# A change to a kernel

A Trainium2 kernel in raw Bass. Each change is traced through the code before it is run; then its result is given, and at the end why.

## The inputs

From the reference program:

~~~python
kernel_name = 'mk_vit_tower_d1_tok_img1024_r4_b50127'
~~~

The reference program's inputs, by name, type and shape:

~~~text
x: float32 [64, 3, 96, 96]
L0_tok_W: float32 [256, 768]
L0_tok_b: float32 [256]
L0_tok_class_token: float32 [1, 1, 256]
L0_tok_pos_embedding: float32 [1, 37, 256]
L0_attn_Wq: float32 [256, 256]
L0_attn_bq: float32 [256]
L0_attn_Wk: float32 [256, 256]
L0_attn_bk: float32 [256]
L0_attn_Wv: float32 [256, 256]
L0_attn_bv: float32 [256]
L0_attn_Wo: float32 [256, 256]
L0_attn_bo: float32 [256]
L0_attn_R: float32 [16, 16]
L0_ffn_rms_w: float32 [256]
L0_ffn_gate_w: float32 [8, 256]
L0_ffn_W1: float32 [8, 256, 1024]
L0_ffn_b1: float32 [8, 1024]
L0_ffn_W2: float32 [8, 1024, 256]
L0_ffn_b2: float32 [8, 256]
~~~

## The kernel

This version passes the check below. Parts that the changes do not touch are left out, as marked.

~~~python
from contextlib import ExitStack
import concourse.bass as bass
from concourse import mybir
F32 = mybir.dt.float32
F32R = mybir.dt.float32r
I32 = mybir.dt.int32
ALU = mybir.AluOpType
ACT = mybir.ActivationFunctionType
AX = mybir.AxisListType
P = 128
IMGS, N = 64, 37
T = IMGS * N
NT = -(-T // P)
D = 256
KD = D // P
PIX = 768
KP = PIX // P
# ... lines 18 to 22 left out
NE, FF = 8, 1024
KF = FF // P
NS = (T + NE * (P - 1)) // P
LN_EPS, RMS_EPS, Z_EPS = 1e-5, 1e-6, 1e-8
KB = 1024
def pipeline(eng, n, skew, body, first=None, by=2):
    lo = first or (skew + 1 + by) // by * by
    hi = n // by * by
    for i in range(lo):
        body(i, i % by)
    with eng.Fori(lo // by, hi // by) as j:
        for u in range(by):
            body(by * j + u, u)
    for i in range(hi, n + skew):
        body(i, i % by)
def inside(i, n):
    return not isinstance(i, int) or 0 <= i < n
def after(eng, sem, count):
# ... lines 41 to 47 stand in the diff
        def at(name, shape, dt, offset):
            return nc.alloc_sbuf_tensor_at(name, shape, dt, offset=offset)
        def sem(name):
            return ctx.enter_context(nc.semaphore(name))
        arena_bytes = 212832
        base = -(-nc.sbuf_base // 32) * 32
        ctx.enter_context(nc.sbuf_tensor("arena", [P, arena_bytes // 4], F32))
        class Region:
            def __init__(self, start, end):
                self.at, self.end = start, end
            def put(self, name, shape, dt):
                size = 4
                for s in shape[1:]:
                    size *= s
                size = -(-size // 32) * 32
                t = at(name, shape, dt, base + self.at)
                self.at += size
                assert self.at <= self.end, (name, self.at, self.end)
                return t
        EB = 4 * (KD * FF + KF * D)
        wff = at("wff", [P, NE, KD * FF + KF * D], F32, base)
        WEMB = KP * D
        WQKV = 3 * KD * D
        top0 = NE * EB
        low = Region(0, 2 * EB)
        wemb_hi = low.put("wemb_hi", [P, KP, D], F32R)
        wemb_lo = low.put("wemb_lo", [P, KP, D], F32R)
        x_raw = [low.put(f"x_raw{p}", [P, KP + 1, P], F32) for p in range(2)]
# ... lines 76 to 84 left out
        w_raw = late1.put("w_raw", [P, WEMB + WQKV + KD * D], F32)
# ... lines 86 to 93 left out
        top = Region(top0, arena_bytes)
        cst = top.put("cst", [P, 5 * P + 2], F32)
        ident, mask = cst[:, 0:P], cst[:, P:2 * P]
        upper, ones = cst[:, 2 * P:3 * P], cst[:, 3 * P:4 * P]
        iota = cst[:, 4 * P:5 * P]
        valid = cst[:, 5 * P:5 * P + 1]
        id1 = top.put("id1", [P, NT], F32)
        small = top.put("small", [P, (3 + 1 + NE) * KD], F32)
        b_c = small[:, 0:3 * KD].rearrange("p (a k) -> p a k", k=KD)
        rms_c = small[:, 3 * KD:4 * KD]
# ... lines 104 to 110 stand in the diff
        bn = [top.put(f"bn{p}", [P, 6], F32) for p in range(2)]
        gidx = top.put("gidx", [P, NS], I32)
        sidx = top.put("sidx", [P, NS], I32)
        slot_score = top.put("slot_score", [P, NS], F32)
# ... lines 115 to 117 left out
        e_tile = top.put("e_tile", [P, NS], I32)
        t19_0 = top.put("t19_0", [P, NT], F32)
        t19_1 = top.put("t19_1", [P, NT], F32)
        t19_2 = top.put("t19_2", [P, NT], F32)
# ... lines 122 to 124 left out
        b1_bc = top.put("b1_bc", [P, NE, FF], F32)
        b2_bc = top.put("b2_bc", [P, NE, D], F32)
        work_start = top.at
# ... lines 128 to 151 left out
        oh = [work3.put(f"oh{p}", [P, KD, P], F32R) for p in range(4)]
        ol = [work3.put(f"ol{p}", [P, KD, P], F32R) for p in range(4)]
        work3b = Region(work.at, arena_bytes)
        g_tok = [work3b.put(f"g_tok{p}", [P, D], F32) for p in range(4)]
# ... lines 156 to 162 stand in the diff
        tot = rr.put("tot", [P, NE, NT], F32)
        mx = rr.put("mx", [P, NT], F32)
        t19 = [t19_0, t19_1, t19_2] + [rr.put(f"t19_{i}", [P, NT], F32) for i in range(3, 6)]
        slot_i = rr.put("slot_i", [P, NT], I32)
        st_i = rr.put("st_i", [P, NT], I32)
        sp_i = rr.put("sp_i", [P, NT], I32)
        t8 = [rr.put(f"t8_{i}", [P, NE], F32) for i in range(6)]
        t8i = rr.put("t8i", [P, NE], I32)
        t26 = [rr.put(f"t26_{i}", [P, NS], F32) for i in range(3)]
        cmp26 = rr.put("cmp26", [P, NS, NE], F32)
# ... lines 173 to 208 stand in the diff
        CST = 16 * 5
# ... lines 210 to 233 stand in the diff
            with sp.Fori(1, NT // 2) as j:
                load_x(2 * j, 0)
                load_x(2 * j + 1, 1)
            load_x(NT - 1, (NT - 1) % 2)
            def load_expert(e, done):
                sp.dma_start(wff[:, e, 0:KD * FF].rearrange("p (k f) -> p k f", k=KD),
                             W1[e].rearrange("(k p) f -> p k f", p=P)).then_inc(done, 16)
                sp.dma_start(wff[:, e, KD * FF:].rearrange("p (k d) -> p k d", k=KF),
                             W2[e].rearrange("(k p) d -> p k d", p=P)).then_inc(done, 16)
            sp.wait_ge(S.xn_lo_ready, NT)
            load_expert(0, S.wff_in)
            load_expert(1, S.wff_in)
            sp.wait_ge(S.out_ready, NG)
            for e in range(2, 5):
                load_expert(e, S.wff_in)
# ... lines 249 to 259 stand in the diff
            sp.dma_start(b2_bc[:], b2[None].broadcast_to([P, NE, D])).then_inc(S.bias_in, 16)
        @block.gpsimd
        def _(pool):
            nc.gpsimd.memset(rbd_raw[:], 0.0).then_inc(S.rbd_zero, 1)
            for p in range(2):
                nc.gpsimd.memset(kp[p][:, :, :, N:], 0.0).then_inc(S.zeroed, 1)
# ... lines 266 to 278 stand in the diff
                    after(pool, S.emb_mm if h else S.emb_half, i - 1)
                    ks = slice(h * HB, h * HB + HB)
                    nc.gpsimd.tensor_tensor(x_lo[p][:, ks, :], x_raw[p][:, ks, :], x_hi[p][:, ks, :].bitcast(F32),
                                            ALU.subtract).then_inc(S.x_lo_ready, 1)
            pipeline(pool, NT, 0, body)
            pool.wait_ge(S.xn_lo_ready, NT)
            nc.gpsimd.memset(outT[:, :, T:], 0.0).then_inc(S.tail_zero, 1)
            def low_out(i, p):
                settle(pool, S.oh_ready, i + 1, S.cst_in, CST)
                after(pool, S.wo_mm, i - 3)
# ... lines 289 to 305 stand in the diff
                pool.wait_ge(S.gi_ready, t + 1)
                nc.gpsimd.tensor_tensor(spare[:], spare[:], spare[:], ALU.add)
                nc.gpsimd.indirect_dma_start(
# ... lines 309 to 314 stand in the diff
                pool.wait_ge(S.si_ready, t + 1)
                nc.gpsimd.tensor_tensor(spare[:], spare[:], spare[:], ALU.add)
                nc.gpsimd.indirect_dma_start(
                    out_rows, bass.IndirectOffsetOnAxis(ap=si[p][:, 0:1], axis=0), o_sb[p][:], None,
                    bounds_check=T - 1, oob_is_err=False).then_inc(o_saved[p], 16)
            def body4(t, p):
                if inside(t, NS):
                    gather(t, p)
                if inside(t - 3, NS):
                    scatter(t - 3, 1 - p)
            pipeline(pool, NS, 3, body4)
            pool.wait_ge(S.o_saved0, 16 * (NS // 2))
# ... lines 327 to 335 stand in the diff
                    for h in range(2):
# ... lines 337 to 342 stand in the diff
                    nc.scalar.activation(std[:, p:p + 1], mvt[p][:, 1:2], ACT.Sqrt,
                                         bias=eps_ln[:, 0:1]).then_inc(S.std_ready, 1)
                j = i - 3
                if inside(j, NT):
                    act.wait_ge(S.xhat_T, j + 1)
# ... lines 348 to 354 stand in the diff
                    nc.scalar.mul(r_hi[:], rbd_raw[:], 0.25).then_inc(S.w_hi, 1)
            pipeline(act, NT, 3, body)
            def proj(g, mm, pair, hi, hi_ready, sq, sq_ready, bias_row, free):
                act.wait_ge(mm, g + 1)
# ... lines 359 to 367 left out
            def pairs(g, js):
                for j in js:
                    act.wait_ge(S.pair_T, 4 * g + j + 1)
                    after(act, S.kv_mm, 4 * g + j - 1)
                    nc.scalar.copy(kv_t[j % 2][:], bk(6 + j % 2)).then_inc(S.pair_ready, 1)
            def attend(i, p):
# ... lines 374 to 385 left out
                if inside(g, NG):
                    act.wait_ge(S.fq_mm, g + 1)
                    after(act, S.o_mm, g - 1)
                    nc.scalar.activation(qp[p][:], bank[0][:, :, 0:GC], ACT.Exp).then_inc(S.qp_ready, 1)
# ... lines 390 to 394 left out
            def high_out(i, p):
                if inside(i, NT):
                    after(act, S.wo_mm, i - 3)
                    nc.scalar.copy(oh[p][:], outT[:, :, bass.ds(i * P, P)]).then_inc(S.oh_ready, 1)
                j = i - 2
                if inside(j, NT):
                    act.wait_ge(S.h2_bn, j + 1)
                    nc.scalar.copy(h_tok[:, bass.ds(j, 1), :].rearrange("p a d -> p (a d)"),
                                   bk((p + 2) % 4)[:, 0:D]).then_inc(S.h2_kept, 1)
            act.wait_ge(S.out_ready, NG)
            act.wait_ge(S.tail_zero, 1)
            pipeline(act, NT, 2, high_out, 4, 4)
            act.wait_ge(S.mv_ready, NT)
# ... lines 408 to 444 stand in the diff
                                ALU.add).then_inc(S.tab_sum, 1)
            dve.wait_ge(S.tab_sum, 2)
            dve.wait_ge(S.tab_done, 1)
            V.tensor_copy(tab[0:N, :], tab_raw[0:N, :])
            V.tensor_copy(tab_tmp[64:64 + N, :], tab_raw[64:64 + N, :]).then_inc(S.tab_hi, 1)
            dve.wait_ge(S.tab_hi, 1)
            V.tensor_tensor(tab[64:64 + N, :], tab_raw[64:64 + N, :], tab_tmp[64:64 + N, :].bitcast(F32),
# ... lines 452 to 457 stand in the diff
                    dve.wait_ge(S.emb_mm, j + 1)
                    V.tensor_copy(h_tok[:, bass.ds(j, 1), :].rearrange("p a d -> p (a d)"),
                                  bk(1 - p)[:, 0:D]).then_inc(S.h_ready, 1)
                    V.bn_stats(bn[1 - p][:], bk(1 - p)[:, 0:D]).then_inc(S.bn_done, 1)
# ... lines 462 to 464 left out
                if inside(j, NT):
                    dve.wait_ge(S.std_ready, j + 1)
                    V.reciprocal(rstd[:, p:p + 1], std[:, p:p + 1]).then_inc(S.rstd_ready, 1)
# ... lines 468 to 470 left out
                    V.tensor_scalar(xhat[p][:], h_tok[:, bass.ds(j, 1), :].rearrange("p a d -> p (a d)"),
                                    mvt[p][:, 0:1], rstd[:, p:p + 1],
                                    ALU.subtract, ALU.mult).then_inc(S.xhat_ready, 1)
# ... lines 474 to 496 left out
            def low_part(g, pair, bias_row, hi, hi_ready, other, lo, lo_ready, free):
# ... lines 498 to 500 left out
                for m in range(KD):
                    ins = V.scalar_tensor_tensor(lo[:, m, :], bank[pair][:, m, 0:GC], b_c[:, bias_row, m:m + 1],
                                                 hi[:, m, :].bitcast(F32), ALU.add, ALU.subtract)
                ins.then_inc(lo_ready, 1)
            def mask_kv(g, p, half_i):
                dve.wait_ge(S.kv_mm, 4 * g + 2 * half_i + 2)
                after(dve, S.o_mm, g)
                for u in range(2):
                    ins = V.tensor_tensor(kv_sb[:, half_i, u, :].rearrange("p (a c) -> p a c", a=4),
# ... lines 510 to 512 left out
            def attend(i, p):
# ... lines 514 to 528 left out
                if inside(h, NG):
# ... lines 530 to 532 left out
                    V.tensor_tensor(outT[:, :, bass.ds(h * GC, GC)], bank[2][:, :, 0:GC], s_sb[:],
                                    ALU.mult).then_inc(S.out_ready, 1)
            pipeline(dve, NG, 1, attend, 2)
            def stats(i, p):
                dve.wait_ge(S.wo_mm, i + 1)
                V.bn_stats(bn[p % 2][:], bk(p)[:, 0:D]).then_inc(S.h2_bn, 1)
                settle(dve, S.h2_bn, i + 1, S.cst_in, CST)
                V.bn_aggr(mvt[p % 2][:], bn[p % 2][:]).then_inc(S.h2_mv, 1)
                dve.wait_ge(S.h2_mv, i + 1)
                V.tensor_copy(mv[:, bass.ds(i, 1), :].rearrange("p a s -> p (a s)"), mvt[p % 2][:]).then_inc(S.mv_ready, 1)
            pipeline(dve, NT, 0, stats, by=4)
            steps = [0]
            def step(ins, name=None):
                steps[0] += 1
                ins.then_inc(S.batch, 1)
                dve.wait_ge(S.batch, steps[0])
            dve.wait_ge(S.rt_act, 1)
            step(V.reciprocal(rstd[:], std[:]))
            step(V.tensor_tensor(t19[1][:], rstd[:], rstd[:], ALU.mult))
            V.tensor_tensor(t19[0][:], t19[1][:], mv[:, :, 1], ALU.mult).then_inc(S.rt_pe, 1)
# ... lines 553 to 669 stand in the diff
                return nc.tensor.matmul(o, lhsT, rhs, start=first, stop=last, skip_group_check=True)
            def mm3(o, w, x, first, last):
# ... lines 672 to 679 stand in the diff
                    after(pe, S.bn_done, i - 1)
# ... lines 681 to 690 stand in the diff
                    pe.wait_ge(S.xhat_ready, j + 1)
                    after(pe, S.xn_lo_ready, j - 1)
                    for k in range(KD):
                        ins = nc.tensor.transpose(bk(2 + p)[:, k * P:(k + 1) * P], xhat[p][:, k * P:(k + 1) * P], ident)
# ... lines 695 to 780 left out
            def wo(i, p):
# ... lines 782 to 785 left out
                pe.wait_ge(S.ol_ready, i + 1)
# ... lines 787 to 789 left out
                ins.then_inc(S.wo_mm, 1)
            pe.wait_ge(S.bo_ready, 1)
            pipeline(pe, NT, 0, wo, by=4)
            def gate_tile(i, p):
                if inside(i, NT):
                    pe.wait_ge(S.g_ready, i + 1)
                    after(pe, S.gT_ready, i - 1)
                    for k in range(KD):
                        ins = nc.tensor.transpose(bk(2 + p % 2)[:, k * P:(k + 1) * P], g_tok[p][:, k * P:(k + 1) * P], ident)
                    ins.then_inc(S.gT_mm, 1)
                j = i - 1
# ... lines 801 to 852 stand in the diff
                    pe.wait_ge(S.actT_a, t + 1)
# ... lines 854 to 864 stand in the diff
    from concourse.bass_utils import run_bass_kernel_spmd
    f = np.float32
    def blocks(w):
# ... lines 868 to 872 left out
    xin = np.zeros((NT, P, KP + 1, P), x.dtype)
# ... lines 874 to 881 left out
    w_all = np.concatenate([blocks(np.asarray(inputs[n]).T) for n in
# ... lines 883 to 885 left out
        np.eye(P, dtype=f), (head[:, None] == head[None, :]).astype(f),
        (np.arange(P)[:, None] < np.arange(P)[None, :]).astype(f), np.ones((P, P), f),
        np.tile(np.arange(P, dtype=f), (P, 1)),
# ... lines 889 to 891 left out
    small = np.concatenate([np.asarray(inputs[n]).reshape(KD, P).T for n in
# ... lines 893 to 908 left out
~~~

## The check

Each version is built for the chip and then run in the instruction-level simulator with its race detector on. The run must end, and the outputs must be finite and agree with the reference within bounds. A version can fail by a data race, a semaphore race, a deadlock, NaN or inf, wrong values, a read of memory that it has not written, or a refusal by the build. The simulator fills memory that was never written with NaN and refuses most reads of bytes that still belong to an earlier tile.

## Change 1, to the kernel above

~~~diff
--- before.py
+++ after.py
@@ -41,7 +41,8 @@
     if not isinstance(count, int) or count > 0:
         eng.wait_ge(sem, count)
 def settle(eng, sem, count, settled, value):
-    eng.wait_ge(settled, value)
+    if not isinstance(count, int):
+        eng.wait_ge(settled, value)
     eng.wait_ge(sem, count)
 def vit_kernel(nc, xin, w_all, Rm, tok_b, cls_tok, pos, small_d, bo, W1, b1, W2, b2, consts, ids, out):
     with ExitStack() as ctx:
@@ -104,7 +105,10 @@
         gate_sb = small[:, 4 * KD:].rearrange("p (k e) -> p k e", k=KD)
         eps_ln = top.put("eps_ln", [P, 1], F32)
         eps_z = top.put("eps_z", [P, 1], F32)
+        gate_rms = top.put("gate_rms", [P, KD, NE], F32)
+        unit = top.put("unit", [P, NE * NT], F32)
         mv = top.put("mv", [P, NT, 2], F32)
+        mr = top.put("mr", [P, NT, 2], F32)
         std = top.put("std", [P, NT], F32)
         rstd = top.put("rstd", [P, NT], F32)
         mvt = [top.put(f"mvt{p}", [P, 2], F32) for p in range(2)]
@@ -156,7 +160,6 @@
         gT = [work3b.put(f"gT{p}", [P, KD, P], F32) for p in range(2)]
         R = NE * NT
         rr = Region(h_start, bias_start)
-        logit = rr.put("logit", [P, NE, NT], F32)
         onehot = rr.put("onehot", [P, NE, NT], F32)
         rt1 = rr.put("rt1", [P, NE, NT], F32)
         rt2 = rr.put("rt2", [P, NE, NT], F32)
@@ -173,36 +176,37 @@
         st_hot = rr.put("st_hot", [P, NT, NS], F32)
         sc_hi = rr.put("sc_hi", [P, NT], F32R)
         payload = rr.put("payload", [P, NT, 3, NS], F32R)
-        sp_hot = [rr.put(f"sp_hot{p}", [P, P], F32R) for p in range(2)]
+        sp_hot = Region(work_start, arena_bytes).put("sp_hot", [P, NT, P], F32R)
         ffn_a, ffn_b = Region(h_start, bias_start), Region(work_start, arena_bytes)
         act_f = [ffn_a.put(f"act_f{p}", [P, FF], F32) for p in range(2)]
         actT = [ffn_a.put(f"actT{p}", [P, KF, P], F32) for p in range(2)]
         h2c = [ffn_a.put(f"h2c{p}", [P, D], F32) for p in range(2)]
         y_sb = ffn_a.put("y_sb", [P, D], F32)
-        row = [ffn_b.put(f"row{p}", [P, 2 * D], F32) for p in range(2)]
+        row = [ffn_b.put(f"row{p}", [P, D + 2], F32) for p in range(2)]
+        x_sb = [ffn_b.put(f"x_sb{p}", [P, D], F32) for p in range(2)]
         xT = [ffn_b.put(f"xT{p}", [P, KD, P], F32) for p in range(2)]
         o_sb = [ffn_b.put(f"o_sb{p}", [P, D], F32) for p in range(2)]
         bank = [ctx.enter_context(nc.psum_tensor(f"bank{i}", [P, 2, 512], F32)) for i in range(4)]
         def bk(i):
             return bank[i // 2][:, i % 2, :]
-        rows_d = nc.dram_tensor("rows_scratch", [NT * P, 2 * D], F32).ap()
+        rows_d = nc.dram_tensor("rows_scratch", [NT * P, D + 2], F32).ap()
         out_rows = out.rearrange("b n d -> (b n) d")
         s = {}
         for name in (
-            "w_in tab_in cst_in zeroed w_emb_hi w_emb_split w_hi w_split tab_sum tab_hi tab_lo tab_done blk_done rbd_zero r_in "
+            "w_in0 w_in1 w_rest_in tab_in cst_in zeroed w_emb_hi w_emb_lo w_hi w_split tab_sum tab_hi tab_lo tab_done blk_done rbd_zero r_in "
             "x_in0 x_in1 x_hi_ready x_lo_ready emb_half emb_mm h_ready bn_done var_ready std_ready rstd_ready xhat_ready "
             "xhat_T xn_hi_ready xn_lo_ready tail_zero bo_hi bo_ready "
             "v_mm q_mm k_mm v_ready q_hi_ready q_lo_ready sq_ready k_hi_ready k_lo_ready sk_ready fq_mm fk_mm "
             "qp_ready kp_ready pair_T pair_ready kv_mm kv_ready z_ready s_mm o_mm s_copied out_ready "
-            "oh_ready ol_ready wo_mm h2_bn h2_mv h2_kept mv_ready batch g_ready g_saved0 g_saved1 g_saved2 g_saved3 h2_saved gT_mm gT_ready logits_mm "
-            "rt rt_act rt_pe hot_ready hot_mm payload_ready table_mm tables "
+            "oh_ready ol_ready wo_mm h2_bn h2_mv h2_kept mv_ready batch mr_ready mr_saved g_ready h2_saved gate_done gT_mm gT_ready logits_mm "
+            "rt rt_act rt_pe st_hot_ready hot_ready hot_mm payload_ready payload_pool gather_table tables "
             "wff_in bias_in "
-            "gi_ready si_ready row_in0 row_in1 row_copied x_T xT_ready s1_mm pre_act act_ready act_T actT_a actT_b s2_mm y_ready o_ready "
+            "gi_ready si_ready row_in0 row_in1 x_ready row_copied x_T xT_ready s1_mm pre_act act_ready act_T actT_a actT_b s2_mm y_ready o_ready "
             "o_saved0 o_saved1"
         ).split():
             s[name] = sem(name)
         S = type("S", (), s)
-        x_in, g_saved = [S.x_in0, S.x_in1], [S.g_saved0, S.g_saved1, S.g_saved2, S.g_saved3]
+        x_in = [S.x_in0, S.x_in1]
         row_in, o_saved = [S.row_in0, S.row_in1], [S.o_saved0, S.o_saved1]
         block = ctx.enter_context(nc.Block())
         QC = WEMB + WQKV
@@ -210,24 +214,25 @@
         HB = KP // 2
         @block.sync
         def _(sp):
-            sp.dma_start(w_raw[:, 0:WEMB], w_all[:, 0:WEMB]).then_inc(S.w_in, 16)
+            def load_x(i, p):
+                after(sp, S.x_lo_ready, 2 * (i - 1))
+                sp.dma_start(x_raw[p][:], xin[bass.ds(i, 1)].rearrange("a p k t -> (a p) k t")
+                             if not isinstance(i, int) else xin[i]).then_inc(x_in[p], 16)
+            wh = HB * D
+            sp.dma_start(w_raw[:, 0:wh], w_all[:, 0:wh]).then_inc(S.w_in0, 16)
+            load_x(0, 0)
+            sp.dma_start(w_raw[:, wh:WEMB], w_all[:, wh:WEMB]).then_inc(S.w_in1, 16)
             for o in (0, 64):
                 sp.dma_start(tab_raw[o:o + N, :], pos[0]).then_inc(S.tab_in, 16)
                 sp.dma_start(tab_add[o:o + 1, :], cls_tok[0]).then_inc(S.tab_in, 16)
                 sp.dma_start(tab_add[o + 1:o + N, :], tok_b[None, :].broadcast_to([N - 1, D])).then_inc(S.tab_in, 16)
-            def load_x(i, p):
-                after(sp, S.x_lo_ready, 2 * (i - 1))
-                sp.dma_start(x_raw[p][:], xin[bass.ds(i, 1)].rearrange("a p k t -> (a p) k t")
-                             if not isinstance(i, int) else xin[i]).then_inc(x_in[p], 16)
-            load_x(0, 0)
+            load_x(1, 1)
             sp.dma_start(cst[:], consts).then_inc(S.cst_in, 16)
+            sp.dma_start(small[:], small_d).then_inc(S.cst_in, 16)
             sp.dma_start(id1[:], ids).then_inc(S.cst_in, 16)
-            sp.dma_start(small[:], small_d).then_inc(S.cst_in, 16)
             for o in (0, 64):
                 sp.dma_start(bo_raw[o:o + 1, :], bo[None, :]).then_inc(S.cst_in, 16)
-            load_x(1, 1)
-            sp.wait_ge(S.w_in, 16)
-            sp.dma_start(w_raw[:, WEMB:], w_all[:, WEMB:]).then_inc(S.w_in, 16)
+            sp.dma_start(w_raw[:, WEMB:], w_all[:, WEMB:]).then_inc(S.w_rest_in, 16)
             sp.wait_ge(S.rbd_zero, 1)
             for h in range(P // HD):
                 sp.dma_start(rbd_raw[h * HD:(h + 1) * HD, h * HD:(h + 1) * HD], Rm).then_inc(S.r_in, 16)
@@ -249,11 +254,11 @@
             for i in range(0, NT, 4):
                 n = min(4, NT - i)
                 sp.wait_ge(S.h2_kept, i + n)
-                sp.dma_start(rows_d[i * P:(i + n) * P, D:].rearrange("(i p) d -> p i d", p=P),
+                sp.dma_start(rows_d[i * P:(i + n) * P, 0:D].rearrange("(i p) d -> p i d", p=P),
                              h_tok[:, i:i + n, :]).then_inc(S.h2_saved, 16)
-            for e in range(NE):
-                sp.wait_ge(S.g_ready, 2 * e + 2)
-                sp.dma_start(b1_bc[:, e, :], b1[e:e + 1, :].broadcast_to([P, FF])).then_inc(S.bias_in, 16)
+            sp.wait_ge(S.mr_ready, 1)
+            sp.dma_start(rows_d[:, D:].rearrange("(i p) d -> p i d", p=P), mr[:]).then_inc(S.mr_saved, 16)
+            sp.dma_start(b1_bc[:], b1[None].broadcast_to([P, NE, FF])).then_inc(S.bias_in, 16)
             sp.wait_ge(S.ol_ready, NT)
             for e in range(5, NE):
                 load_expert(e, S.wff_in)
@@ -266,13 +271,8 @@
                 nc.gpsimd.memset(vt[p][:, :, :, N:], 0.0).then_inc(S.zeroed, 1)
             nc.gpsimd.memset(eps_ln[:], LN_EPS).then_inc(S.zeroed, 1)
             nc.gpsimd.memset(spare[:], 0.0)
+            nc.gpsimd.memset(unit[:], 1.0)
             nc.gpsimd.memset(eps_z[:], Z_EPS).then_inc(S.zeroed, 1)
-            pool.wait_ge(S.w_in, 16)
-            pool.wait_ge(S.w_emb_hi, 1)
-            nc.gpsimd.tensor_tensor(wemb_lo[:].rearrange("p k d -> p (k d)"), w_raw[:, 0:WEMB],
-                                    wemb_hi[:].rearrange("p k d -> p (k d)").bitcast(F32),
-                                    ALU.subtract).then_inc(S.w_emb_split, 1)
-            pool.wait_ge(S.cst_in, CST)
             def body(i, p):
                 for h in range(2):
                     settle(pool, S.x_hi_ready, 2 * i + h + 1, S.cst_in, CST)
@@ -289,17 +289,15 @@
                 nc.gpsimd.tensor_tensor(ol[p][:], outT[:, :, bass.ds(i * P, P)], oh[p][:].bitcast(F32),
                                         ALU.subtract).then_inc(S.ol_ready, 1)
             pipeline(pool, NT, 0, low_out, by=4)
-            def save_g(i, p):
-                pool.wait_ge(S.g_ready, i + 1)
-                pool.dma_start(rows_d[bass.ds(i * P, P), 0:D], g_tok[p][:]).then_inc(g_saved[p], 16)
-            pipeline(pool, NT, 0, save_g, by=4)
-            pool.wait_ge(S.tables, 1)
+            pool.wait_ge(S.st_hot_ready, 1)
+            for c, val in ((0, id1[:]), (2, t19_2[:])):
+                nc.gpsimd.tensor_tensor(payload[:, :, c, :], st_hot[:], val[:, :, None].broadcast_to([P, NT, NS]),
+                                        ALU.mult).then_inc(S.payload_pool, 1)
             pool.wait_ge(S.h2_saved, 16 * 5)
-            for p in range(4):
-                pool.wait_ge(g_saved[p], 16 * len(range(p, NT, 4)))
+            pool.wait_ge(S.mr_saved, 16)
             def gather(t, p):
-                pool.wait_ge(S.tables, 1)
-                after(pool, S.x_T, t - 1)
+                pool.wait_ge(S.gather_table, 1)
+                after(pool, S.x_ready, t - 1)
                 after(pool, S.row_copied, t - 1)
                 after(pool, row_in[p], 16 * (t // 2))
                 nc.gpsimd.tensor_copy(gi[p][:], gidx[:, bass.ds(t, 1)]).then_inc(S.gi_ready, 1)
@@ -309,6 +307,8 @@
                     row[p][:], None, rows_d, bass.IndirectOffsetOnAxis(ap=gi[p][:, 0:1], axis=0)
                 ).then_inc(row_in[p], 16)
             def scatter(t, p):
+                if isinstance(t, int):
+                    pool.wait_ge(S.tables, 1)
                 settle(pool, S.o_ready, t + 1, S.tables, 1)
                 after(pool, o_saved[p], 16 * (t // 2))
                 nc.gpsimd.tensor_copy(si[p][:], sidx[:, bass.ds(t, 1)]).then_inc(S.si_ready, 1)
@@ -327,9 +327,11 @@
             pool.wait_ge(S.o_saved1, 16 * (NS // 2))
         @block.scalar
         def _(act):
-            act.wait_ge(S.w_in, 16)
-            nc.scalar.copy(wemb_hi[:].rearrange("p k d -> p (k d)"), w_raw[:, 0:WEMB]).then_inc(S.w_emb_hi, 1)
-            act.wait_ge(S.zeroed, 6)
+            def w_half(h):
+                act.wait_ge(S.w_in1 if h else S.w_in0, 16)
+                nc.scalar.copy(wemb_hi[:, h * HB:(h + 1) * HB, :].rearrange("p k d -> p (k d)"),
+                               w_raw[:, h * HB * D:(h + 1) * HB * D]).then_inc(S.w_emb_hi, 1)
+            w_half(0)
             def body(i, p):
                 if inside(i, NT):
                     act.wait_ge(x_in[p], 16 * (i // 2 + 1))
@@ -337,6 +339,10 @@
                         after(act, S.emb_mm if h else S.emb_half, i - 1)
                         ks = slice(HB, KP + 1) if h else slice(0, HB)
                         nc.scalar.copy(x_hi[p][:, ks, :], x_raw[p][:, ks, :]).then_inc(S.x_hi_ready, 1)
+                    if isinstance(i, int) and i == 0:
+                        w_half(1)
+                    if isinstance(i, int) and i == 1:
+                        act.wait_ge(S.zeroed, 6)
                 j = i - 2
                 if inside(j, NT):
                     act.wait_ge(S.var_ready, j + 1)
@@ -348,7 +354,7 @@
                     nc.scalar.copy(xn_hi[:, :, bass.ds(j * P, P)],
                                    bk(3 - p)[:, 0:D].rearrange("p (k t) -> p k t", k=KD)).then_inc(S.xn_hi_ready, 1)
                 if isinstance(i, int) and i == 2:
-                    act.wait_ge(S.w_in, 32)
+                    act.wait_ge(S.w_rest_in, 16)
                     nc.scalar.copy(wq_hi[:].rearrange("p a k d -> p (a k d)"), w_raw[:, WEMB:QC]).then_inc(S.w_hi, 1)
                     nc.scalar.copy(wo_hi[:].rearrange("p k d -> p (k d)"), w_raw[:, QC:]).then_inc(S.w_hi, 1)
                     act.wait_ge(S.r_in, 16 * (P // HD))
@@ -408,37 +414,42 @@
             nc.scalar.activation(std[:], mv[:, :, 1], ACT.Sqrt, bias=eps_ln[:, 0:1]).then_inc(S.rt_act, 1)
             act.wait_ge(S.batch, 3)
             nc.scalar.activation(std[:], t19[0][:], ACT.Sqrt).then_inc(S.rt_act, 1)
-            def scale_gT(i, p):
+            def copy_gT(i, p):
                 act.wait_ge(S.gT_mm, i + 1)
                 after(act, S.logits_mm, i - 1)
-                for k in range(KD):
-                    ins = nc.scalar.mul(gT[p][:, k, :], bk(2 + p)[:, k * P:(k + 1) * P], rms_c[:, k:k + 1])
-                ins.then_inc(S.gT_ready, 1)
-            pipeline(act, NT, 0, scale_gT)
-            act.wait_ge(S.rt, 5)
+                nc.scalar.copy(gT[p][:].rearrange("p k t -> p (k t)"), bk(2 + p)[:, 0:D]).then_inc(S.gT_ready, 1)
+            pipeline(act, NT, 0, copy_gT)
+            act.wait_ge(S.rt, 3)
             nc.scalar.activation(rt2[:], rt1[:], ACT.Exp).then_inc(S.rt_act, 1)
-            def body4(t, p):
+            def body4(i, p):
+                t, q = i - 1, 1 - p
                 if inside(t, NS):
                     act.wait_ge(S.x_T, t + 1)
                     after(act, S.s1_mm, t - 1)
                     for k in range(KD):
-                        ins = nc.scalar.mul(xT[p][:, k, :], bk(6)[:, k * P:(k + 1) * P], rms_c[:, k:k + 1])
+                        ins = nc.scalar.mul(xT[q][:, k, :], bk(6)[:, k * P:(k + 1) * P], rms_c[:, k:k + 1])
                     ins.then_inc(S.xT_ready, 1)
-                t = t - 2
+                t = i - 3
                 if inside(t, NS):
                     act.wait_ge(S.act_T, t + 1)
                     after(act, S.s2_mm, t - 1)
-                    nc.scalar.copy(actT[p][:, 0:KF // 2, :].rearrange("p k t -> p (k t)"), bk(4)).then_inc(S.actT_a, 1)
-                t, p = t + 1, 1 - p
+                    nc.scalar.copy(actT[q][:, 0:KF // 2, :].rearrange("p k t -> p (k t)"), bk(4)).then_inc(S.actT_a, 1)
+                t = i - 2
                 if inside(t, NS):
                     act.wait_ge(S.pre_act, t + 1)
                     nc.scalar.activation(act_f[p][:], act_f[p][:], ACT.Silu).then_inc(S.act_ready, 1)
             act.wait_ge(S.tables, 1)
-            pipeline(act, NS, 2, body4)
+            pipeline(act, NS, 3, body4)
         @block.vector
         def _(dve):
             V = nc.vector
             V.memset(tab[:].bitcast(F32), 0.0).then_inc(S.tab_done, 1)
+            for h in range(2):
+                dve.wait_ge(S.w_emb_hi, h + 1)
+                V.tensor_tensor(wemb_lo[:, h * HB:(h + 1) * HB, :].rearrange("p k d -> p (k d)"),
+                                w_raw[:, h * HB * D:(h + 1) * HB * D],
+                                wemb_hi[:, h * HB:(h + 1) * HB, :].rearrange("p k d -> p (k d)").bitcast(F32),
+                                ALU.subtract).then_inc(S.w_emb_lo, 1)
             dve.wait_ge(S.tab_in, 96)
             for o in (0, 64):
                 V.tensor_tensor(tab_raw[o:o + N, :], tab_raw[o:o + N, :], tab_add[o:o + N, :],
@@ -452,6 +463,7 @@
                             ALU.subtract).then_inc(S.tab_done, 1)
             dve.wait_ge(S.cst_in, CST)
             V.tensor_scalar(blk[:], mask, -0.5 / HD, None, ALU.mult).then_inc(S.blk_done, 1)
+            V.tensor_tensor(gate_rms[:], gate_sb, rms_c[:, :, None].broadcast_to([P, KD, NE]), ALU.mult).then_inc(S.gate_done, 1)
             def body(i, p):
                 j = i - 1
                 if inside(j, NT):
@@ -553,117 +565,156 @@
             dve.wait_ge(S.rt_pe, 1)
             step(V.tensor_scalar(t19[0][:], t19[0][:], RMS_EPS, None, ALU.add))
             dve.wait_ge(S.rt_act, 2)
+            V.tensor_copy(mr[:, :, 0], mv[:, :, 0])
             step(V.reciprocal(t19[2][:], std[:]))
-            step(V.tensor_tensor(rstd[:], rstd[:], t19[2][:], ALU.mult))
+            V.tensor_tensor(mr[:, :, 1], rstd[:], t19[2][:], ALU.mult).then_inc(S.mr_ready, 1)
             def norm2(i, p):
                 after(dve, S.gT_mm, i - 3)
-                after(dve, g_saved[p], 16 * (i // 4))
                 V.tensor_scalar(g_tok[p][:], h_tok[:, bass.ds(i, 1), :].rearrange("p a d -> p (a d)"),
-                                mv[:, bass.ds(i, 1), 0], rstd[:, bass.ds(i, 1)],
+                                mr[:, bass.ds(i, 1), 0], mr[:, bass.ds(i, 1), 1],
                                 ALU.subtract, ALU.mult).then_inc(S.g_ready, 1)
             dve.wait_ge(S.h2_kept, NT)
+            dve.wait_ge(S.mr_ready, 1)
             pipeline(dve, NT, 0, norm2, by=4)
             def it(x):
                 return x[:, None, :].broadcast_to([P, NE, NT])
             def ex(x):
                 return x[:, :, None].broadcast_to([P, NE, NT])
             tiles_last = "p e i -> p i e"
-            count = [0]
-            def rstep(ins):
-                count[0] += 1
+            flat = "p e i -> p (e i)"
+            done = {}
+            def r(name, ins):
+                done[name] = len(done) + 1
                 ins.then_inc(S.rt, 1)
-                dve.wait_ge(S.rt, count[0])
+            def need(name):
+                dve.wait_ge(S.rt, done[name])
             dve.wait_ge(S.h2_saved, 16 * 5)
             dve.wait_ge(S.logits_mm, NT)
-            rstep(V.tensor_copy(logit[:].rearrange(tiles_last), bk(4)[:, 0:R].rearrange("p (i e) -> p i e", e=NE)))
-            rstep(V.tensor_reduce(mx[:], logit[:].rearrange(tiles_last), AX.X, ALU.max))
-            rstep(V.tensor_tensor(onehot[:], logit[:], it(mx), ALU.is_equal))
+            logit = bk(4)[:, 0:R]
+            logit_ei = logit.rearrange("p (i e) -> p e i", e=NE)
+            r("max", V.tensor_reduce(mx[:], logit.rearrange("p (i e) -> p i e", e=NE), AX.X, ALU.max))
+            need("max")
+            r("is_max", V.tensor_tensor(onehot[:], logit_ei, it(mx), ALU.is_equal))
+            r("below", V.tensor_tensor(rt1[:], logit_ei, it(mx), ALU.subtract))
             prio = iota[:, NE:0:-1]
-            rstep(V.tensor_tensor(onehot[:], onehot[:], ex(prio), ALU.mult))
-            rstep(V.tensor_tensor(rt1[:], logit[:], it(mx), ALU.subtract))
-            rstep(V.tensor_reduce(t19[0][:], onehot[:].rearrange(tiles_last), AX.X, ALU.max))
-            rstep(V.tensor_tensor(onehot[:], it(t19[0]), ex(prio), ALU.is_equal))
-            rstep(V.tensor_scalar(onehot[:, :, NT - 1], onehot[:, :, NT - 1], valid, None, ALU.mult))
+            need("is_max")
+            r("prio", V.tensor_tensor(onehot[:], onehot[:], ex(prio), ALU.mult))
+            need("prio")
+            r("first", V.tensor_reduce(t19[0][:], onehot[:].rearrange(tiles_last), AX.X, ALU.max))
+            need("first")
+            r("onehot", V.tensor_tensor(onehot[:], it(t19[0]), ex(prio), ALU.is_equal))
+            need("onehot")
+            r("valid", V.tensor_scalar(onehot[:, :, NT - 1], onehot[:, :, NT - 1], valid, None, ALU.mult))
             dve.wait_ge(S.rt_act, 3)
-            rstep(V.tensor_reduce(t19[1][:], rt2[:].rearrange(tiles_last), AX.X, ALU.add))
-            rstep(V.reciprocal(t19[1][:], t19[1][:]))
-            rstep(V.tensor_scalar(t19[1][:, NT - 1:NT], t19[1][:, NT - 1:NT], valid, None, ALU.mult))
-            rstep(V.tensor_copy(sc_hi[:], t19[1][:]))
-            rstep(V.tensor_tensor(t19[2][:], t19[1][:], sc_hi[:].bitcast(F32), ALU.subtract))
+            r("sum", V.tensor_reduce(t19[1][:], rt2[:].rearrange(tiles_last), AX.X, ALU.add))
             dve.wait_ge(S.rt_pe, 2)
-            rstep(V.tensor_copy(tot[:].rearrange("p e i -> p (e i)"), bk(6)[:, 0:R]))
-            rstep(V.memset(rt2[:], 1.0))
-            flat = "p e i -> p (e i)"
-            rstep(V.tensor_tensor_scan(rt1[:].rearrange(flat), rt2[:].rearrange(flat), tot[:].rearrange(flat), 0.0,
-                                       ALU.mult, ALU.add))
-            rstep(V.tensor_tensor(tot[:], rt1[:], tot[:], ALU.subtract))
-            rstep(V.tensor_tensor(t8[0][:], rt1[:, :, NT - 1], tot[:, :, 0], ALU.subtract))
-            rstep(V.tensor_scalar(t8i[:], t8[0][:], float(P - 1), None, ALU.add))
-            rstep(V.tensor_scalar(t8i[:], t8i[:], 7, None, ALU.arith_shift_right))
-            rstep(V.tensor_copy(t8[1][:], t8i[:]))
-            rstep(V.tensor_tensor_scan(t8[2][:], rt2[:, 0, 0:NE], t8[1][:], 0.0, ALU.mult, ALU.add))
-            rstep(V.tensor_tensor(t8[3][:], t8[2][:], t8[1][:], ALU.subtract))
-            rstep(V.scalar_tensor_tensor(t8[4][:], t8[3][:], float(P), tot[:, :, 0], ALU.mult, ALU.subtract))
-            rstep(V.tensor_tensor(rt1[:].rearrange(flat), bk(5)[:, 0:R], tot[:].rearrange(flat), ALU.add))
-            rstep(V.tensor_tensor(rt1[:], rt1[:], ex(t8[4]), ALU.add))
-            rstep(V.tensor_tensor(rt1[:], rt1[:], onehot[:], ALU.mult))
-            rstep(V.tensor_reduce(t19[3][:], rt1[:].rearrange(tiles_last), AX.X, ALU.add))
-            rstep(V.tensor_copy(slot_i[:], t19[3][:]))
-            rstep(V.tensor_scalar(st_i[:], slot_i[:], 7, None, ALU.arith_shift_right))
-            rstep(V.tensor_scalar(sp_i[:], slot_i[:], P - 1, None, ALU.bitwise_and))
-            rstep(V.tensor_copy(t19[4][:], st_i[:]))
-            rstep(V.tensor_copy(t19[5][:], sp_i[:]))
-            rstep(V.tensor_tensor(st_hot[:], iota[:, None, 0:NS].broadcast_to([P, NT, NS]),
-                                  t19[4][:, :, None].broadcast_to([P, NT, NS]), ALU.is_equal))
-            for c, val in enumerate((id1[:], sc_hi[:].bitcast(F32), t19[2][:])):
-                V.tensor_tensor(payload[:, :, c, :], st_hot[:], val[:, :, None].broadcast_to([P, NT, NS]),
-                                ALU.mult).then_inc(S.payload_ready, 1)
-            def hot(i, p):
-                after(dve, S.hot_mm, i - 1)
-                V.tensor_scalar(sp_hot[p][:], iota, t19[5][:, bass.ds(i, 1)], None, ALU.is_equal).then_inc(S.hot_ready, 1)
-            pipeline(dve, NT, 0, hot)
-            rstep(V.tensor_tensor(cmp26[:], iota[:, 0:NS, None].broadcast_to([P, NS, NE]),
-                                  t8[2][:, None, :].broadcast_to([P, NS, NE]), ALU.is_ge))
-            rstep(V.tensor_reduce(t26[0][:], cmp26[:], AX.X, ALU.add))
-            rstep(V.tensor_scalar(e_tile[:], t26[0][:], float(NE - 1), None, ALU.min))
+            r("tot", V.tensor_copy(tot[:].rearrange("p e i -> p (e i)"), bk(6)[:, 0:R]))
+            need("sum")
+            r("score", V.reciprocal(t19[1][:], t19[1][:]))
+            need("tot")
+            r("scan", V.tensor_tensor_scan(rt1[:].rearrange(flat), unit[:], tot[:].rearrange(flat), 0.0,
+                                           ALU.mult, ALU.add))
+            need("score")
+            r("score_valid", V.tensor_scalar(t19[1][:, NT - 1:NT], t19[1][:, NT - 1:NT], valid, None, ALU.mult))
+            need("scan")
+            r("before", V.tensor_tensor(tot[:], rt1[:], tot[:], ALU.subtract))
+            need("score_valid")
+            r("score_hi", V.tensor_copy(sc_hi[:], t19[1][:]))
+            need("before")
+            r("tokens", V.tensor_tensor(t8[0][:], rt1[:, :, NT - 1], tot[:, :, 0], ALU.subtract))
+            need("tokens")
+            r("rank", V.tensor_tensor(rt1[:].rearrange(flat), bk(5)[:, 0:R], tot[:].rearrange(flat), ALU.add))
+            r("round", V.tensor_scalar(t8i[:], t8[0][:], float(P - 1), None, ALU.add))
+            r("score_lo", V.tensor_tensor(t19_2[:], t19[1][:], sc_hi[:].bitcast(F32), ALU.subtract))
+            need("round")
+            r("shift", V.tensor_scalar(t8i[:], t8i[:], 7, None, ALU.arith_shift_right))
+            need("shift")
+            r("tiles", V.tensor_copy(t8[1][:], t8i[:]))
+            need("tiles")
+            r("ends", V.tensor_tensor_scan(t8[2][:], unit[:, 0:NE], t8[1][:], 0.0, ALU.mult, ALU.add))
+            need("ends")
+            r("starts", V.tensor_tensor(t8[3][:], t8[2][:], t8[1][:], ALU.subtract))
+            need("starts")
+            r("offset", V.scalar_tensor_tensor(t8[4][:], t8[3][:], float(P), tot[:, :, 0], ALU.mult, ALU.subtract))
+            need("offset")
+            r("slots", V.tensor_tensor(rt1[:], rt1[:], ex(t8[4]), ALU.add))
+            need("slots")
+            r("own", V.tensor_tensor(rt1[:], rt1[:], onehot[:], ALU.mult))
+            need("own")
+            r("slot", V.tensor_reduce(t19[3][:], rt1[:].rearrange(tiles_last), AX.X, ALU.add))
+            need("slot")
+            r("slot_i", V.tensor_copy(slot_i[:], t19[3][:]))
+            need("slot_i")
+            r("st_i", V.tensor_scalar(st_i[:], slot_i[:], 7, None, ALU.arith_shift_right))
+            r("sp_i", V.tensor_scalar(sp_i[:], slot_i[:], P - 1, None, ALU.bitwise_and))
+            need("st_i")
+            r("st", V.tensor_copy(t19[4][:], st_i[:]))
+            need("sp_i")
+            r("sp", V.tensor_copy(t19[5][:], sp_i[:]))
+            need("st")
+            V.tensor_tensor(st_hot[:], iota[:, None, 0:NS].broadcast_to([P, NT, NS]),
+                            t19[4][:, :, None].broadcast_to([P, NT, NS]), ALU.is_equal).then_inc(S.st_hot_ready, 1)
+            need("sp")
+            for a, b in ((0, NT // 2), (NT // 2, NT)):
+                V.tensor_tensor(sp_hot[:, a:b, :], iota[:, None, :].broadcast_to([P, b - a, P]),
+                                t19[5][:, a:b, None].broadcast_to([P, b - a, P]), ALU.is_equal).then_inc(S.hot_ready, 1)
+                if a == 0:
+                    dve.wait_ge(S.st_hot_ready, 1)
+                    V.tensor_tensor(payload[:, :, 1, :], st_hot[:], sc_hi[:].bitcast(F32)[:, :, None].broadcast_to([P, NT, NS]),
+                                    ALU.mult).then_inc(S.payload_ready, 1)
+            r("passed", V.tensor_tensor(cmp26[:], iota[:, 0:NS, None].broadcast_to([P, NS, NE]),
+                                        t8[2][:, None, :].broadcast_to([P, NS, NE]), ALU.is_ge))
+            need("passed")
+            r("e", V.tensor_reduce(t26[0][:], cmp26[:], AX.X, ALU.add))
+            need("e")
+            r("e_tile", V.tensor_scalar(e_tile[:], t26[0][:], float(NE - 1), None, ALU.min))
             dve.wait_ge(S.hot_mm, NT)
-            rstep(V.tensor_copy(t26[0][:], bk(7)[:, 0:NS]))
-            rstep(V.tensor_scalar(t26[1][:], t26[0][:], -1.0, 0.0, ALU.add, ALU.max))
-            rstep(V.tensor_copy(gidx[:], t26[1][:]))
-            rstep(V.tensor_scalar(t26[1][:], t26[0][:], 0.0, 4096.0, ALU.is_equal, ALU.mult))
-            rstep(V.scalar_tensor_tensor(sidx[:], t26[0][:], -1.0, t26[1][:], ALU.add, ALU.add))
-            rstep(V.tensor_copy(t26[2][:], bk(7)[:, NS:2 * NS]))
+            V.tensor_scalar(gidx[:], bk(7)[:, 0:NS], -1.0, 0.0, ALU.add, ALU.max).then_inc(S.gather_table, 1)
+            r("empty", V.tensor_scalar(t26[1][:], bk(7)[:, 0:NS], 0.0, 4096.0, ALU.is_equal, ALU.mult))
+            r("score_part", V.tensor_copy(t26[2][:], bk(7)[:, NS:2 * NS]))
+            need("empty")
+            r("sidx", V.scalar_tensor_tensor(sidx[:], bk(7)[:, 0:NS], -1.0, t26[1][:], ALU.add, ALU.add))
+            need("score_part")
             V.tensor_tensor(slot_score[:], bk(7)[:, 2 * NS:3 * NS], t26[2][:], ALU.add).then_inc(S.tables, 1)
             def body4(i, p):
-                t = i - 2
+                q = 1 - p
+                t = i - 3
                 if inside(t, NS):
                     dve.wait_ge(S.act_T, t + 1)
                     after(dve, S.s2_mm, t - 1)
-                    V.tensor_copy(actT[p][:, KF // 2:, :].rearrange("p k t -> p (k t)"), bk(5)).then_inc(S.actT_b, 1)
-                t, r = i - 1, 1 - p
+                    V.tensor_copy(actT[q][:, KF // 2:, :].rearrange("p k t -> p (k t)"), bk(5)).then_inc(S.actT_b, 1)
+                t = i - 2
                 if inside(t, NS):
                     e = dve.value_load(e_tile[0:1, bass.ds(t, 1)], min_val=0, max_val=NE - 1)
+                    if isinstance(t, int) and t == 0:
+                        dve.wait_ge(S.bias_in, 32)
                     dve.wait_ge(S.s1_mm, t + 1)
                     after(dve, S.act_T, t - 1)
-                    V.tensor_tensor(act_f[r][:].rearrange("p (a f) -> p a f", a=2), bank[r][:],
+                    V.tensor_tensor(act_f[p][:].rearrange("p (a f) -> p a f", a=2), bank[p][:],
                                     b1_bc[:, bass.ds(e, 1), :].rearrange("p a (b f) -> p (a b) f", b=2),
                                     ALU.add).then_inc(S.pre_act, 1)
-                t = i - 2
+                t = i - 3
                 if inside(t, NS):
                     e = dve.value_load(e_tile[0:1, bass.ds(t, 1)], min_val=0, max_val=NE - 1)
                     dve.wait_ge(S.s2_mm, t + 1)
                     V.tensor_tensor(y_sb[:], bk(7)[:, 0:D], b2_bc[:, bass.ds(e, 1), :].rearrange("p a d -> p (a d)"),
                                     ALU.add).then_inc(S.y_ready, 1)
                     dve.wait_ge(S.y_ready, t + 1)
-                    after(dve, o_saved[p], 16 * (t // 2))
-                    V.scalar_tensor_tensor(o_sb[p][:], y_sb[:], slot_score[:, bass.ds(t, 1)], h2c[p][:],
+                    after(dve, o_saved[q], 16 * (t // 2))
+                    V.scalar_tensor_tensor(o_sb[q][:], y_sb[:], slot_score[:, bass.ds(t, 1)], h2c[q][:],
                                            ALU.mult, ALU.add).then_inc(S.o_ready, 1)
+                t = i - 1
+                if inside(t, NS):
+                    dve.wait_ge(row_in[q], 16 * (t // 2 + 1))
+                    after(dve, S.o_ready, t - 1)
+                    V.tensor_copy(h2c[q][:], row[q][:, 0:D]).then_inc(S.row_copied, 1)
                 if inside(i, NS):
                     dve.wait_ge(row_in[p], 16 * (i // 2 + 1))
-                    after(dve, S.o_ready, i - 1)
-                    V.tensor_copy(h2c[p][:], row[p][:, D:]).then_inc(S.row_copied, 1)
-            dve.wait_ge(S.bias_in, 16 * (NE + 1))
-            pipeline(dve, NS, 2, body4)
+                    after(dve, S.x_T, i - 1)
+                    V.tensor_scalar(x_sb[p][:], row[p][:, 0:D], row[p][:, D:D + 1], row[p][:, D + 1:D + 2],
+                                    ALU.subtract, ALU.mult).then_inc(S.x_ready, 1)
+            dve.wait_ge(S.tables, 1)
+            pipeline(dve, NS, 3, body4)
         @block.tensor
         def _(pe):
             def mm(o, lhsT, rhs, first, last):
@@ -672,8 +723,6 @@
                 mm(o, w[1], x[0], first, False)
                 mm(o, w[0], x[1], False, False)
                 return mm(o, w[0], x[0], False, last)
-            pe.wait_ge(S.w_emb_split, 1)
-            pe.wait_ge(S.tab_done, 2)
             def stage1(i, p):
                 if inside(i, NT):
                     after(pe, S.h_ready, i - 1)
@@ -681,10 +730,14 @@
                     for k in range(KP):
                         if k % HB == 0:
                             pe.wait_ge(S.x_lo_ready, 2 * i + k // HB + 1)
+                            if isinstance(i, int) and i == 0:
+                                pe.wait_ge(S.w_emb_lo, k // HB + 1)
                         ins = mm3(bk(p)[:, 0:D], (x_hi[p][:, k, :], x_lo[p][:, k, :]),
                                   (wemb_hi[:, k, :], wemb_lo[:, k, :]), k == 0, False)
                         if k == HB - 1:
                             ins.then_inc(S.emb_half, 1)
+                    if isinstance(i, int) and i == 0:
+                        pe.wait_ge(S.tab_done, 2)
                     mm(bk(p)[:, 0:D], x_hi[p][:, KP, :], tab[:], False, True).then_inc(S.emb_mm, 1)
                 j = i - 2
                 if inside(j, NT):
@@ -801,52 +854,55 @@
                 if inside(j, NT):
                     pe.wait_ge(S.gT_ready, j + 1)
                     for k in range(KD):
-                        ins = mm(bk(4)[:, bass.ds(j * NE, NE)], gT[(p + 1) % 2][:, k, :], gate_sb[:, k, :], k == 0, k == KD - 1)
+                        ins = mm(bk(4)[:, bass.ds(j * NE, NE)], gT[(p + 1) % 2][:, k, :], gate_rms[:, k, :], k == 0, k == KD - 1)
                     ins.then_inc(S.logits_mm, 1)
             pe.wait_ge(S.out_ready, NG)
+            pe.wait_ge(S.gate_done, 1)
             pipeline(pe, NT, 1, gate_tile, by=4)
-            pe.wait_ge(S.rt, 8)
+            pe.wait_ge(S.rt, 7)
             mm(bk(5)[:, 0:R], upper, onehot[:].rearrange("p e i -> p (e i)"), True, True)
             mm(bk(6)[:, 0:R], ones, onehot[:].rearrange("p e i -> p (e i)"), True, True).then_inc(S.rt_pe, 1)
-            pe.wait_ge(S.payload_ready, 3)
-            def table(i, p):
-                pe.wait_ge(S.hot_ready, i + 1)
-                first = isinstance(i, int) and i == 0
-                last = isinstance(i, int) and i == NT - 1
-                mm(bk(7)[:, 0:3 * NS], sp_hot[p][:], payload[:, bass.ds(i, 1), :, :].rearrange("p a c s -> p (a c s)"),
-                   first, last).then_inc(S.hot_mm, 1)
-            pipeline(pe, NT, 0, table)
+            pe.wait_ge(S.payload_ready, 1)
+            pe.wait_ge(S.payload_pool, 2)
+            for i in range(NT):
+                if i in (0, NT // 2):
+                    pe.wait_ge(S.hot_ready, 1 if i == 0 else 2)
+                mm(bk(7)[:, 0:3 * NS], sp_hot[:, i, :], payload[:, i, :, :].rearrange("p c s -> p (c s)"),
+                   i == 0, i == NT - 1).then_inc(S.hot_mm, 1)
             def x_T(t, p):
-                pe.wait_ge(row_in[p], 16 * (t // 2 + 1))
+                pe.wait_ge(S.x_ready, t + 1)
                 after(pe, S.xT_ready, t)
                 for k in range(KD):
-                    ins = nc.tensor.transpose(bk(6)[:, k * P:(k + 1) * P], row[p][:, k * P:(k + 1) * P], ident)
+                    ins = nc.tensor.transpose(bk(6)[:, k * P:(k + 1) * P], x_sb[p][:, k * P:(k + 1) * P], ident)
                 ins.then_inc(S.x_T, 1)
             def weights(e, start, n):
                 return wff[:, bass.ds(e, 1), start:start + n].rearrange("p a n -> p (a n)")
             def body4(i, p):
-                if inside(i, NS):
-                    x_T(i, p)
-                t = i - 2
+                q = 1 - p
+                if inside(i - 1, NS):
+                    x_T(i - 1, q)
+                t = i - 3
                 if inside(t, NS):
                     pe.wait_ge(S.act_ready, t + 1)
                     after(pe, S.actT_a, t)
                     after(pe, S.actT_b, t)
                     for k in range(KF):
                         ins = nc.tensor.transpose(bk(4 + k // 4)[:, (k % 4) * P:(k % 4 + 1) * P],
-                                                  act_f[p][:, k * P:(k + 1) * P], ident)
+                                                  act_f[q][:, k * P:(k + 1) * P], ident)
                     ins.then_inc(S.act_T, 1)
-                t = i - 1
+                t = i - 2
                 if inside(t, NS):
                     e = pe.value_load(e_tile[0:1, bass.ds(t, 1)], min_val=0, max_val=NE - 1)
+                    if isinstance(t, int) and t == 0:
+                        pe.wait_ge(S.wff_in, 16 * 2 * NE)
                     pe.wait_ge(S.xT_ready, t + 1)
                     after(pe, S.pre_act, t - 1)
                     for f in range(2):
                         for k in range(KD):
-                            ins = mm(bank[1 - p][:, f, :], xT[1 - p][:, k, :], weights(e, k * FF + f * 512, 512),
+                            ins = mm(bank[p][:, f, :], xT[p][:, k, :], weights(e, k * FF + f * 512, 512),
                                      k == 0, k == KD - 1)
                     ins.then_inc(S.s1_mm, 1)
-                t = i - 2
+                t = i - 3
                 if inside(t, NS):
                     e = pe.value_load(e_tile[0:1, bass.ds(t, 1)], min_val=0, max_val=NE - 1)
                     after(pe, S.o_ready, t)
@@ -854,11 +910,10 @@
                     for k in range(KF):
                         if k == KF // 2:
                             pe.wait_ge(S.actT_b, t + 1)
-                        ins = mm(bk(7)[:, 0:D], actT[p][:, k, :], weights(e, KD * FF + k * D, D), k == 0, k == KF - 1)
+                        ins = mm(bk(7)[:, 0:D], actT[q][:, k, :], weights(e, KD * FF + k * D, D), k == 0, k == KF - 1)
                     ins.then_inc(S.s2_mm, 1)
             pe.wait_ge(S.tables, 1)
-            pe.wait_ge(S.wff_in, 16 * 2 * NE)
-            pipeline(pe, NS, 2, body4)
+            pipeline(pe, NS, 3, body4)
 def kernel(**inputs):
     import numpy as np
     import concourse.bacc as bacc
~~~

### Trace

1. Diff order:
- `settle` waits on its second semaphore only inside loops.
- `gate_rms`, `unit`, `mr` are added to `top`; `logit` goes; `sp_hot` becomes [P,19,128] at `work_start`; `row` becomes D+2 wide; `x_sb` is new; `rows_d` is 258 wide.
- Semaphores: `w_in0/1`, `w_rest_in`, `w_emb_lo`, `mr_ready`, `mr_saved`, `gate_done`, `st_hot_ready`, `payload_pool`, `gather_table`, `x_ready` come in; `g_saved*` goes.
- SP loads are reordered; `mr` is stored; b1 becomes one DMA.
- Pool loses the weight split and g saves, and gains two payload products.
- ACT splits the weight copy and uses skew 3.
- DVE takes the weight split, renamed routing steps, and x normalisation.
- PE waits move; the gate uses `gate_rms`; the table loop is unrolled; skew is 3.

2. `settle`. Which int-count reader needed the dropped wait? Pool's `body` and `low_out` read x_raw, x_hi, outT and oh, none loaded under `cst_in`. DVE's `stats` follows its own `dve.wait_ge(S.cst_in, CST)`. `scatter` adds `pool.wait_ge(S.tables, 1)` for ints. Pool reads `id1` only after `st_hot_ready`, which follows DVE's cst wait. The five cst DMAs (cst, small, id1, two bo) still total 80.

3. Space. NT = 19, NS = 26. `top` grows by 64 + 608 + 160 = 832 bytes. `rr` loses 608 + 1024. `ffn_b` goes from 8192 to 2112 + 3·2048 = 8256. `sp_hot` takes 9728 from `work_start`. The work puts are left out, so the total cannot be formed; this stays a residual risk.

4. Start-up. ACT: `w_half(0)` after w_in0, x_hi(0) without PE waits (i−1 = −1), then `w_half(1)`. DVE waits `w_emb_hi` 1 and 2 and raises `w_emb_lo`. Is there a cycle? SP issues w0, x0, w1, the tables and x1 without waits, since `after(sp, S.x_lo_ready, 2 * (i - 1))` is −2 and 0. PE at i=0 waits w_emb_lo 1 at k=0 and 2 at k=3, then tab_done 2 before the table matmul. ACT at i=2 waits emb_half 1, which that supplies. No cycle.

5. `zeroed`: two kp, two vt and two eps make 6. ACT waits at i=1; the first Sqrt is at i=2. `unit` is memset before `eps_z` on Pool, so eps_z's completion on all cores, which run in order, follows it; DVE's later reads sit behind ACT's zeroed wait through the chain of results.

6. `mr`. The column 0 copy precedes a `step` that waits; column 1 increments `mr_ready`. SP waits for it and writes rows_d columns 256:258, disjoint from 0:256. Pool waits h2_saved 80 and mr_saved 16 before any gather. norm2 waits mr_ready itself. g_tok[p] for tile i needs tile i−4 transposed: gT_mm ≥ i−3, present.

7. b1 is now loaded at mr_ready. Does its space still hold something? mr_ready follows all 19 wo matmuls, so oh, ol and outT are finished. g_tok and gT remain in use, but the old code also wrote b1 slices while those rotated. bias_in reaches 32 with two DMAs, the value waited for at t=0.

8. Routing. Count the names: max 1, is_max 2, below 3, prio 4, first 5, onehot 6, valid 7. ACT's `S.rt, 3` covers rt1; PE's `S.rt, 7` covers the final onehot. rt1 is overwritten by scan after rt_act 3. `tokens` reads rt1 and tot; `rank` overwrites rt1 after need("tokens"). `score_lo` reads sc_hi, issued before `tokens`, whose count is waited for. `slots` follows need("offset"), a count beyond rank. Each operation has at most one PSUM tensor input: logit with mx, bk(5) with tot, bk(7) with t26.

9. rr lies over bytes other stages used; the kept h2_saved 80 and logits_mm 19 waits stand before `max`. sp_hot is written after logits_mm 19, so g_tok/gT readers are done.

10. Payload. Pool writes c=0 and c=2, DVE c=1; PE waits payload_pool 2, payload_ready 1 and hot_ready 1, then 2 at i=9. t19_2 is last written by `score_lo`, before st_hot on the in-order DVE. Pool waits for nothing from PE here.

11. `gather_table` fires early: could a gather into `row` land on sp_hot still being read? DVE waits `S.hot_mm, NT` before the gidx write, so every table matmul has completed. Gathers do not use rr. `sidx` precedes slot_score on DVE's strict FIFO, and `tables` is raised by the latter.

12. FFN parity: p = i%2. t=i−1 and i−3 use q, t=i−2 uses p: xT[q] written, xT[p] read one trip later; act_f[p], then act_f[q]; bank[p] on both PE and DVE. At i=3: PE x_T(2), act_T(0), s1(1), s2(0); at i=28: act_T(25) and s2(25) only. Int trips 0..5, loop 6..25, tail 26..28.

13. Reuse: gather t overwrites row t−2 and waits x_ready and row_copied ≥ t−1. x_sb waits x_T ≥ i−1; h2c waits o_ready ≥ t−1, already met by o_sb(i−3) in that trip.

14. Deadlock, middle trip i=10. PE x_T(9) needs x_ready 10 from the end of DVE trip 9, which needs s2(6), PE trip 9. act_T(7) needs silu(7), ACT trip 9, needing pre_act(7), DVE trip 9, and s1(7), PE trip 9. s2(7) needs actT_b(7), the first act of DVE trip 10. Pool gather(10) needs row_copied 9, DVE trip 9; o_sb(7) needs o_saved 48, through scatter(5) in Pool trip 8. It all points backwards.

15. Values: rms folded into gate_rms along the contracted rows equals scaling gT; gate_done guards it. xT keeps its rms scaling. Row columns 256 and 257 are mean and scale, used as subtract then multiply.

16. Weighing: the riskiest new access is the early gather over sp_hot, closed by `dve.wait_ge(S.hot_mm, NT)`. No printed line yields a fault; the unseen work-space total is the main doubt. The version is forecast to pass.

Verdict before the run: it passes the check (chance of passing: 84 in 100).

### Result

The version passed the check.

## Why change 1 passed

A near version failed with a semaphore race:

~~~text
SemaphoreRace: Activation (I-626) waits for semaphore $100 w_in >= 16, which can be met by SP (I-184) (incremented it to 16) and also by SP (I-186) (incremented it to 32): on hardware the wait may pass after either.
~~~

From that version to this one (the hunks that bear on the fault; 5 others are left out):

~~~diff
--- before.py
+++ after.py
@@ -194,10 +194,10 @@
         s = {}
         for name in (
-            "w_in tab_in cst_in zeroed w_emb_hi w_emb_lo w_hi w_split tab_sum tab_hi tab_lo tab_done blk_done rbd_zero r_in "
+            "w_in0 w_in1 w_rest_in tab_in cst_in zeroed w_emb_hi w_emb_lo w_hi w_split tab_sum tab_hi tab_lo tab_done blk_done rbd_zero r_in "
             "x_in0 x_in1 x_hi_ready x_lo_ready emb_half emb_mm h_ready bn_done var_ready std_ready rstd_ready xhat_ready "
             "xhat_T xn_hi_ready xn_lo_ready tail_zero bo_hi bo_ready "
             "v_mm q_mm k_mm v_ready q_hi_ready q_lo_ready sq_ready k_hi_ready k_lo_ready sk_ready fq_mm fk_mm "
             "qp_ready kp_ready pair_T pair_ready kv_mm kv_ready z_ready s_mm o_mm s_copied out_ready "
-            "oh_ready ol_ready wo_mm h2_bn h2_mv h2_kept mv_ready batch mr_ready g_ready h2_saved gate_done gT_mm gT_ready logits_mm "
+            "oh_ready ol_ready wo_mm h2_bn h2_mv h2_kept mv_ready batch mr_ready mr_saved g_ready h2_saved gate_done gT_mm gT_ready logits_mm "
             "rt rt_act rt_pe st_hot_ready hot_ready hot_mm payload_ready payload_pool gather_table tables "
             "wff_in bias_in "
@@ -220,7 +220,7 @@
                              if not isinstance(i, int) else xin[i]).then_inc(x_in[p], 16)
             wh = HB * D
-            sp.dma_start(w_raw[:, 0:wh], w_all[:, 0:wh]).then_inc(S.w_in, 16)
+            sp.dma_start(w_raw[:, 0:wh], w_all[:, 0:wh]).then_inc(S.w_in0, 16)
             load_x(0, 0)
-            sp.dma_start(w_raw[:, wh:WEMB], w_all[:, wh:WEMB]).then_inc(S.w_in, 16)
+            sp.dma_start(w_raw[:, wh:WEMB], w_all[:, wh:WEMB]).then_inc(S.w_in1, 16)
             for o in (0, 64):
                 sp.dma_start(tab_raw[o:o + N, :], pos[0]).then_inc(S.tab_in, 16)
@@ -233,6 +233,5 @@
             for o in (0, 64):
                 sp.dma_start(bo_raw[o:o + 1, :], bo[None, :]).then_inc(S.cst_in, 16)
-            sp.wait_ge(S.w_in, 32)
-            sp.dma_start(w_raw[:, WEMB:], w_all[:, WEMB:]).then_inc(S.w_in, 16)
+            sp.dma_start(w_raw[:, WEMB:], w_all[:, WEMB:]).then_inc(S.w_rest_in, 16)
             sp.wait_ge(S.rbd_zero, 1)
             for h in range(P // HD):
@@ -329,5 +329,5 @@
         def _(act):
             def w_half(h):
-                act.wait_ge(S.w_in, 16 * (h + 1))
+                act.wait_ge(S.w_in1 if h else S.w_in0, 16)
                 nc.scalar.copy(wemb_hi[:, h * HB:(h + 1) * HB, :].rearrange("p k d -> p (k d)"),
                                w_raw[:, h * HB * D:(h + 1) * HB * D]).then_inc(S.w_emb_hi, 1)
@@ -355,5 +355,5 @@
                                    bk(3 - p)[:, 0:D].rearrange("p (k t) -> p k t", k=KD)).then_inc(S.xn_hi_ready, 1)
                 if isinstance(i, int) and i == 2:
-                    act.wait_ge(S.w_in, 48)
+                    act.wait_ge(S.w_rest_in, 16)
                     nc.scalar.copy(wq_hi[:].rearrange("p a k d -> p (a k d)"), w_raw[:, WEMB:QC]).then_inc(S.w_hi, 1)
                     nc.scalar.copy(wo_hi[:].rearrange("p k d -> p (k d)"), w_raw[:, QC:]).then_inc(S.w_hi, 1)
~~~

The easiest place to break is the embedding weight, now loaded in two halves. `load_x(0, 0)` and the second half are issued with no wait for the first, so both weight DMAs can be in flight while `w_half(0)` waits.

The near version counted both on `w_in`. Its ACT wait `16 * (h + 1)` is 16 for h = 0, and the message says SP's I-184 (to 16) or I-186 (to 32) can meet it. The Trainium skill's DMA page gives the rule: engines of one DMA finish independently, so with two DMAs in flight on one semaphore the later one's early increments can fill the count before the earlier has landed. ACT could then copy stale columns `0:wh`. The message does not name the buffer.

This version has `act.wait_ge(S.w_in1 if h else S.w_in0, 16)`, with one DMA on each of `w_in0`, `w_in1` and `w_rest_in`, so 16 can only mean that DMA has landed. In the kernel before the change `w_in` was also shared, but `sp.wait_ge(S.w_in, 16)` stood before the second weight DMA, so the two were never in flight together. The remaining `w_raw` load, on `w_rest_in`, needs no such wait.

Grouped loads on `tab_in` and `cst_in` are waited for at their full totals, 96 and 80.

The trace in hindsight. The forecast was right. Step 4 decided the start-up but looked only for a cycle: it noted that `w_half(0)` comes after `w_in0`, and never asked whether 16 could be met by another DMA. Step 6 likewise recorded the separate `mr_saved` without asking why. Step 8 did close the order of `tokens` before `rank` overwrites `rt1`.

Step 16 chose the gather over `sp_hot`, which `dve.wait_ge(S.hot_mm, NT)` closes, but the near failure lay elsewhere. Step 3 left the space total open, and step 7 rested partly on unprinted layout and on the old code; the simulator pass settles both for this build. The chip was not run.

To carry over. When a load is split into DMAs with no wait between them, check that every wait on a partial count has a semaphore of its own; a shared one is sound only when each increment that the wait does not count is ordered after the wait or after the increments that it counts.
